# A change to a kernel

A Trainium2 kernel in Tile for eight cores. Each change is traced through the code before it is run; then its result is given, and at the end why.

## The inputs

From the reference program:

~~~python
kernel_name = 'mk_conv_attn_hybrid_d2_conv_nchw256_r2_1ec99b'
~~~

The reference program's inputs, by name, type and shape, before any split over the cores:

~~~text
x: bfloat16 [32, 128, 32, 32]
L0_conv_Wq: bfloat16 [128, 128]
L0_conv_bq: bfloat16 [128]
L0_conv_Wk: bfloat16 [128, 128]
L0_conv_bk: bfloat16 [128]
L0_conv_Wv: bfloat16 [128, 128]
L0_conv_bv: bfloat16 [128]
L1_attn_in_proj_w: bfloat16 [2, 512, 128]
L1_attn_conv_w: bfloat16 [2, 256, 4]
L1_attn_conv_b: bfloat16 [2, 256]
L1_attn_x_proj_w: bfloat16 [2, 48, 256]
L1_attn_dt_proj_w: bfloat16 [2, 256, 16]
L1_attn_dt_proj_b: bfloat16 [2, 256]
L1_attn_A_log: bfloat16 [2, 256, 16]
L1_attn_Dp: bfloat16 [2, 256]
L1_attn_out_proj_w: bfloat16 [2, 128, 256]
L1_attn_ln_g: bfloat16 [128]
L1_attn_ln_b: bfloat16 [128]
L1_attn_w1: bfloat16 [256, 128]
L1_attn_b1: bfloat16 [256]
L1_attn_w2: bfloat16 [128, 256]
L1_attn_b2: bfloat16 [128]
L1_ffn_attention_mask: bfloat16 [8, 1, 1, 2048]
L1_ffn_wr: bfloat16 [128, 1]
L1_ffn_br: bfloat16 [1]
L1_ffn_w1: bfloat16 [128, 512]
L1_ffn_b1: bfloat16 [512]
L1_ffn_w2: bfloat16 [512, 128]
L1_ffn_b2: bfloat16 [128]
~~~

## The kernel

This version passes the check below. Parts that the changes do not touch are left out, as marked.

~~~python
import numpy as np
import concourse.bass as bass
from concourse import mybir
from concourse.kernels.custom_comms.mesh import tile_mesh_allgather_device
F32 = mybir.dt.float32
BF = mybir.dt.bfloat16
ALU = mybir.AluOpType
AF = mybir.ActivationFunctionType
AX = mybir.AxisListType
GROUPS = [list(range(8))]
NB = 4
L = 1024
DS = 16
KK = 511
NDG = 2
# ... lines 16 to 18 left out
def kernel(tc, ins, outs):
    nc = tc.nc
    V, S, G, SY = nc.vector, nc.scalar, nc.gpsimd, nc.sync
    PSUM = bass.MemoryType.PSUM
    out = outs[0]
    import contextlib
    with contextlib.ExitStack() as es:
        cp = es.enter_context(tc.tile_pool(name="const", bufs=1))
        bp = es.enter_context(tc.tile_pool(name="batch", bufs=2))
        wp = es.enter_context(tc.tile_pool(name="work", bufs=1))
        po = es.enter_context(tc.tile_pool(name="po", bufs=2, space=PSUM))
        early = tc.tile_pool(name="early", bufs=1, space=PSUM)
        pe_ = early.__enter__()
        cur = {"pool": pe_, "tag": "w", "bufs": 2}
        def use(pool, tag, bufs):
            cur.update(pool=pool, tag=tag, bufs=bufs)
        def o_f():
            return cur["pool"].tile([128, 512], F32, name="o", tag=cur["tag"], bufs=cur["bufs"])
        def o_b():
            return cur["pool"].tile([128, 8, 128], BF, name="ob", tag=cur["tag"], bufs=cur["bufs"])
        BASE = "natural_log_exp_and_others"
        S.preload_act_table_set(BASE)
        act = S.activation
        cols = {"n": 0.0}
        raw_matmul, raw_transpose = nc.tensor.matmul, nc.tensor.transpose
        class PEng:
            def matmul(self, out, lhsT, rhs, **k):
                cols["n"] += out.free_size() * lhsT.shape[0] / 128.0
                return raw_matmul(out, lhsT=lhsT, rhs=rhs, **k)
            def transpose(self, out, a, b):
                cols["n"] += out.shape[-1]
                return raw_transpose(out, a, b)
        T = PEng()
        def cpy(dst, src):
            return act(dst, src, AF.Copy)
        def load_x(b):
            xb = wp.tile([128, L], BF, name="xb")
            SY.dma_start(out=xb[:], in_=ins["x"][b].rearrange("c h w -> c (h w)"))
            return xb
        xb0 = load_x(0)
        rr = {"n": 0}
        def dma(out, in_):
            rr["n"] += 1
            (SY if rr["n"] % 2 else S).dma_start(out=out, in_=in_)
        eye = np.eye(128, dtype=np.float32)
        tab = nc.inline_tensor(
            np.concatenate([eye, eye - 1.0 / 128.0, np.full((128, 128), 1.0 / 128.0, np.float32), np.ones((128, 128), np.float32)], axis=1),
            name="tab_mats",
        )
        mats = cp.tile([128, 4, 128], BF, name="mats")
        G.dma_start(out=mats[:].rearrange("p a b -> p (a b)"), in_=tab[:, :])
        zeros = cp.tile([128, 128], BF, name="zeros")
        V.memset(zeros[:], 0.0)
        zero = zeros[:]
        ident, cent, avg, ones = (mats[:, i, :] for i in range(4))
        def col(name, ap, k, eng=None):
            raw = cp.tile([128, k], BF, name=name + "_r")
            dma(raw[:], ap)
            t = cp.tile([128, k], F32, name=name)
            V.tensor_copy(t[:], raw[:])
            return t
        def colv(name, vec, k):
            return col(name, vec.rearrange("(k p) -> p k", p=128), k)
        def nat(name, ap, shape, tag=None):
            t = wp.tile(shape, BF, name=name, tag=tag) if tag else cp.tile(shape, BF, name=name)
            dma(t[:], ap)
            return t
        def transposed(dst, srcs, eng=None):
            i = 0
            while i < len(srcs):
                n = min(8, len(srcs) - i)
                o = o_b()
                for k in range(n):
                    rows = srcs[i + k].shape[0]
                    cols = srcs[i + k].shape[1]
                    T.transpose(o[:cols, k, :rows], srcs[i + k], ident[:rows, :rows])
                cpy(dst[:, i:i + n, :], o[:dst.shape[0], :n, :dst.shape[2]])
                i += n
        cdd = [nc.dram_tensor(f"cdd{i}", [16, 1024], BF) for i in range(4)]
        gin = [nc.dram_tensor(f"gin{i}", [128, 1024], BF) for i in range(NB)]
        gout = [nc.dram_tensor(f"gout{i}", [8, 128, 1024], BF) for i in range(NB)]
        wqkv_n = wp.tile([128, 3, 128], BF, name="wqkv_n", tag="hs", bufs=4)
        for i, k in enumerate(("Wq", "Wk", "Wv")):
            dma(wqkv_n[:, i, :], ins["L0_conv_" + k][:, :])
        wqkv = cp.tile([128, 3, 128], BF, name="wqkv")
        transposed(wqkv, [wqkv_n[:, i, :] for i in range(3)])
        bq = colv("bq", ins["L0_conv_bq"][:], 1)
        bk = colv("bk", ins["L0_conv_bk"][:], 1)
        bv = colv("bv", ins["L0_conv_bv"][:], 1)
        bqs = cp.tile([128, 1], F32, name="bqs")
        SC = float(128 ** -0.5)
# ... lines 110 to 219 stand in the diff
        def layernorm(src, emit):
            for h in range(2):
                c = o_f()
                T.matmul(c[:], lhsT=centf[:] if src.dtype == F32 else cent, rhs=src[:, H[h]], start=True, stop=True)
                sq = wp.tile([128, 512], BF, name="sq")
                act(sq[:], c[:], AF.Square)
                yield
                v = o_f()
                T.matmul(v[:], lhsT=avg, rhs=sq[:], start=True, stop=True)
                lv = wp.tile([128, 512], F32, name="lv")
                act(lv[:], v[:], AF.Ln, bias=eps[:, 0:1])
                rs = wp.tile([128, 512], F32, name="rstd")
                act(rs[:], lv[:], AF.Exp, scale=-0.5)
                emit(h, c, rs)
                yield
        def attn(b):
            d = st[b] = {k: {} for k in ("xc", "sz", "dt", "uT", "dg", "yg")}
            xb = xb0 if b == 0 else load_x(b)
            yield
            q = wp.tile([128, L], BF, name="q", tag="s0")
            k = wp.tile([128, L], BF, name="k", tag="s1")
            for i, (dst, bias, sc) in enumerate(((q, bqs, SC), (k, bk, 1.0))):
                for h in range(2):
                    o = o_f()
                    T.matmul(o[:], lhsT=wqkv[:, i, :], rhs=xb[:, H[h]], start=True, stop=True)
                    act(dst[:, H[h]], o[:], AF.Identity, bias=bias[:, 0:1], scale=sc)
                yield
            vT = wp.tile([128, 8, 128], BF, name="vT", tag="s2")
            for h in range(2):
                o = o_f()
                for j in range(4):
                    m = h * 4 + j
                    T.matmul(o[:, j * 128:(j + 1) * 128], lhsT=xb[:, m * 128:(m + 1) * 128], rhs=wqkv[:, 2, :], start=True, stop=True)
                cpy(vT[:, h * 4:h * 4 + 4, :], o[:].rearrange("p (a c) -> p a c", a=4))
            yield
            t0 = bp.tile([128, L], F32, name="t0")
            d["t0"] = t0
            ET = {}
            def finish(nh):
                ob = o_f()
                for m in range(8):
                    T.matmul(ob[:], lhsT=ones, rhs=ET[nh][:, m, :], start=(m == 0), stop=(m == 7))
                rb = wp.tile([128, 512], F32, name="rb", tag="rstd")
                act(rb[:], ob[:], AF.Ln)
                act(rb[:], rb[:], AF.Exp, scale=-1.0)
                yield
                oa = o_f()
                for m in range(8):
                    T.matmul(oa[:], lhsT=vT[:, m, :], rhs=ET[nh][:, m, :], start=(m == 0), stop=(m == 7))
                av = wp.tile([128, 512], F32, name="av", tag="lv")
                V.tensor_tensor(av[:], oa[:], rb[:], op=ALU.mult)
                V.scalar_tensor_tensor(t0[:, H[nh]], av[:], bv[:, 0:1], xb[:, H[nh]], op0=ALU.add, op1=ALU.add)
                yield
            nd = wp.tile([128, 8, 128], BF, name="nd")
            def maxima(nb):
                mx2 = wp.tile([128, 2], F32, name="mx2", bufs=2)
                for h in range(2):
                    o = o_f()
                    T.matmul(o[:], lhsT=q[:, nb * 128:(nb + 1) * 128], rhs=k[:, H[h]], start=True, stop=True)
                    V.reduce_max(mx2[:, h:h + 1], o[:], axis=AX.X)
                nm = wp.tile([128, 1], F32, name="nm", bufs=2)
                V.tensor_reduce(nm[:], mx2[:], op=ALU.max, axis=AX.X, negate=True)
                V.tensor_scalar(nd[:, nb, :], ident, nm[:, 0:1], None, op0=ALU.mult)
            for nb in range(4):
                maxima(nb)
                yield
            for nh in range(2):
                ET[nh] = wp.tile([128, 8, 512], BF, name="ET", tag="et")
                for m in range(8):
                    o = o_f()
                    T.matmul(o[:], lhsT=k[:, m * 128:(m + 1) * 128], rhs=q[:, H[nh]], start=True, stop=False)
                    T.matmul(o[:], lhsT=ones, rhs=nd[:, nh * 4:nh * 4 + 4, :].rearrange("p a c -> p (a c)"), start=False, stop=True)
                    act(ET[nh][:, m, :], o[:], AF.Exp)
                    if m % 2:
                        if nh == 0:
                            maxima(4 + m // 2)
                        yield
                yield from finish(nh)
        def pre0(b):
            d = st[b]
            xp = d["xp"] = [wp.tile([128, L + 4], BF, name=f"xp{r}", tag=f"s{r}") for r in range(2)]
            for r in range(2):
                V.memset(xp[r][:, 0:4], 0.0)
            def emit(h, c, rs):
                V.tensor_tensor(xp[0][:, 4 + h * 512:4 + (h + 1) * 512], c[:], rs[:], op=ALU.mult)
# ... lines 305 to 310 stand in the diff
            pa = bp.tile([128, 4, L], BF, name="pa", bufs=2)
            for t in range(2):
                i = r * 2 + t
                d["xc"][i], d["sz"][i] = pa[:, t, :], pa[:, 2 + t, :]
                for h in range(2):
                    o = o_f()
                    for k in range(4):
                        s0 = 1 + k + h * 512
# ... lines 319 to 337 stand in the diff
            o = o_f()
            for j in range(8):
                for hh in range(2):
                    for t in range(2):
# ... lines 342 to 357 stand in the diff
                d["dt"][i] = dt[:, t, :]
                for h in range(2):
                    o = o_f()
                    T.matmul(o[:], lhsT=dtw[:, i, :], rhs=xd[:16, H[h]], start=True, stop=True)
                    act(dt[:, t, H[h]], o[:], AF.Softplus, bias=dtb[:, i:i + 1])
            S.preload_act_table_set(BASE)
# ... lines 364 to 370 stand in the diff
                    dt[:, t, :].rearrange("p (h j q) -> p h j q", h=2, j=8),
                    pa[:, t, :].rearrange("p (h j q) -> p h j q", h=2, j=8),
                    op=ALU.mult,
                )
            yield
            for t in range(2):
                o = o_b()
                for j in range(8):
                    T.transpose(o[:, j, :], uu[t][:, j * 128:(j + 1) * 128], ident)
                uT = bp.tile([128, 8, 128], BF, name="uT", bufs=4)
                cpy(uT[:], o[:])
                d["uT"][2 * r + t] = uT
                yield
        U = [(b, i, s) for b in range(NB) for i in range(4) for s in range(DS)]
        TOT = len(U)
        cbs, at, bt_, hs_, hc_, yt = {}, {}, {}, {}, {}, {}
        def load_c(n):
            b, i, s = U[n]
            cbs[n // 4] = wp.tile([128, 4, L], BF, name="cb", bufs=2)
            SY.dma_start(out=cbs[n // 4][:], in_=cdd[(b * 2 + i // 2) % 4][s:s + 4, :].partition_broadcast(128))
        def decay(n):
            b, i, s = U[n]
            at[n] = wp.tile([128, L], F32, name="a", bufs=6)
            act(at[n][:], st[b]["dt"][i], AF.Exp, scale=aneg[:, i, s:s + 1])
        def inject(n):
            b, i, s = U[n]
            dg, uT = st[b]["dg"][i // 2], st[b]["uT"][i]
            bt_[n] = pb.tile([128, L], F32, name="bps")
            for j in range(8):
                for h in range(2):
                    c0 = h * 512 + j * 64
                    T.matmul(bt_[n][:, c0:c0 + 64], lhsT=uT[h * 64:h * 64 + 64, j, :], rhs=dg[h * 64:h * 64 + 64, j, :, s], start=True, stop=True)
        def scan(n):
            hs_[n] = wp.tile([128, L], BF, name="hs", bufs=4)
            V.tensor_tensor_scan(hs_[n][:], at.pop(n)[:], bt_.pop(n)[:], 0.0, ALU.mult, ALU.add)
        def weigh(n):
            hc_[n] = wp.tile([128, L], BF, name="hc", bufs=4)
            G.tensor_tensor(hc_[n][:], hs_.pop(n)[:], cbs[n // 4][:, n % 4, :], op=ALU.mult)
        def collect(n):
            b, i, s = U[n]
            d = st[b]
            if s == 0:
                yt[0] = py.tile([128, L], F32, name="y")
                for h in range(2):
                    T.matmul(yt[0][:, H[h]], lhsT=ddp[:, i, :], rhs=d["xc"][i][:, H[h]], start=True, stop=False)
            hc = hc_.pop(n)
            for h in range(2):
                T.matmul(yt[0][:, H[h]], lhsT=ident, rhs=hc[:, H[h]], start=False, stop=(s == DS - 1))
            if s == DS - 1:
                yg = wp.tile([128, L], BF, name=f"yg{i}")
                V.tensor_tensor(yg[:], yt[0][:], d["sz"][i], op=ALU.mult)
                d["yg"][i] = yg
        def keep_warm(want):
            while cols["n"] < want:
                T.matmul(yt[0][:, 0:512], lhsT=zero, rhs=mats[:].rearrange("p a b -> p (a b)"), start=False, stop=False)
        def post_m(b):
            d = st[b]
            m = wp.tile([128, L], BF, name="m", tag="m")
            d["m"] = m
# ... lines 430 to 436 stand in the diff
            d = st[b]
            m = d["m"]
            hn = wp.tile([128, L], BF, name="hn", tag="s0")
            def emit(h, c, rs):
                V.tensor_tensor(hn[:, H[h]], c[:], rs[:], op=ALU.mult)
            yield from layernorm(m, emit)
            hid = [wp.tile([128, L], BF, name=f"hid{k}", tag=("s2", "s5")[k]) for k in range(2)]
# ... lines 444 to 461 stand in the diff
            def emit2(h, c, rs):
                V.tensor_tensor(x2f[:, H[h]], c[:], rs[:], op=ALU.mult)
                G.tensor_copy(x2[:, H[h]], x2f[:, H[h]])
# ... lines 465 to 484 stand in the diff
            G.tensor_tensor(base[:], t1[:], x2f[:], op=ALU.add)
            d["sel"] = (wi, rank, base, x2)
            yield
        def postB(b):
            while fill:
                fill.pop(0)()
            wi, rank, base, x2 = st[b]["sel"]
            fh = wp.tile([128, 4, L], BF, name="fh", tag="et")
# ... lines 493 to 507 stand in the diff
            yield 1
            swb = wp.tile([128, L], BF, name="swb", tag="E")
            for h in range(2):
                o = o_f()
                T.matmul(o[:], lhsT=ones, rhs=swd[:, h * 4:h * 4 + 4, :].rearrange("p a c -> p (a c)"), start=True, stop=True)
                cpy(swb[:, H[h]], o[:])
            yield
            res = wp.tile([128, L], BF, name="res", tag="m")
# ... lines 516 to 524 stand in the diff
            yield
            tile_mesh_allgather_device(tc, gout[b][:, :, :], gin[b][:, :], replica_groups=GROUPS)
            def store():
                for r in range(8):
                    SY.dma_start(out=out[r * NB + b].rearrange("c h w -> c (h w)"), in_=gout[b][r])
            later.append(store)
            yield
        def step(g, *where):
            if where:
                use(*where)
            v = next(g, "end")
            rest["n"] = v if isinstance(v, int) else 0
            rest["hold"] = v == "hold"
# ... lines 538 to 549 stand in the diff
        early.__exit__(None, None, None)
        pb = es.enter_context(tc.tile_pool(name="pb", bufs=2, space=PSUM, reuse_waits="tile"))
        py = es.enter_context(tc.tile_pool(name="py", bufs=1, space=PSUM, reuse_waits="tile"))
        use(po, "o", 2)
        def side(b):
            j = []
# ... lines 556 to 575 stand in the diff
            jobs = []
            for b in range(NB):
                jobs += side(b)
                credit, hold, late_n = 0.0, 0, None
# ... lines 580 to 586 stand in the diff
                            advance(jobs)
                    if not rest["hold"]:
                        for _ in range(2 if n else AHEAD):
                            if made < min(n + AHEAD, TOT - 1) + 1:
                                decay(made)
                                made += 1
                    assert made > n
                    if n + 1 < TOT:
                        inject(n + 1)
                    scan(n)
                    weigh(n)
                    if n % 4 == 0 and n + 4 < TOT:
                        load_c(n + 4)
                    if n >= LATE:
                        collect(n - LATE)
                    credit = min(credit + RATES[b], 3.0)
                    while jobs and credit >= 1.0 and n >= max(jobs[0][0], hold):
                        credit -= 1.0
                        advance(jobs)
                        hold = n + rest["n"]
                    if fill and n % 64 > 3:
                        fill.pop(0)()
                    if later:
                        late_n = late_n or n + 10
                        if n == late_n:
                            later.pop()()
                            late_n = None
                    if n >= LATE and U[n - LATE][2] < DS - 1:
                        keep_warm(2500)
            while jobs:
                if not step(jobs[0][1]):
                    jobs.pop(0)
            while later:
                later.pop()()
            for n in range(TOT - LATE, TOT):
                collect(n)
        with tc.manual_schedule(engines={mybir.EngineType.Activation}):
            for g in (post_m(NB - 1), post(NB - 1), postB(NB - 1)):
                while step(g):
                    pass
            later.pop()()
~~~

## The check

Each version is built for the chip and then run in the instruction-level simulator with its race detector on. The run must end, and the outputs must be finite and agree with the reference within bounds. A version can fail by a data race, a semaphore race, a deadlock, NaN or inf, wrong values, a read of memory that it has not written, or a refusal by the build. The simulator fills memory that was never written with NaN and refuses most reads of bytes that still belong to an earlier tile. Tile gives a tile its slot at its first write; tiles of one tag take their slots in the order in which the code first writes them, while other ready work may be reordered; a deadlock over slots is found when the kernel is built. The race detector takes semaphore waits and drains, with what follows from them, as order. Queue order serves between TensorE's matmuls and transposes, except in the row-tile case below; on another engine it does not order a compute instruction's write after an earlier compute instruction's read, whatever the distance. It also counts as data races, when nothing orders them, two engines on one PSUM bank and 32-partition quadrant, reads included; two matmuls from different row tiles of one tiling mode into one bank and quadrant; and two Pool instructions in which different Q7 cores both read or both write the same 16 partitions, the cores being counted from each operand's start partition. A wait on an engine's compute instruction covers its earlier compute instructions. Most reads of SBUF or PSUM bytes last written under another tensor's name are refused, padding included.

## Change 1, to the kernel above

~~~diff
--- before.py
+++ after.py
@@ -110,110 +110,120 @@
         V.tensor_scalar(bqs[:], bq[:], SC, None, op0=ALU.mult)
         eps = cp.tile([128, 1], F32, name="eps")
         V.memset(eps[:], 1e-5)
-        aneg = b1f = b2f = br = centf = convb = convw = cw = ddp = dgd = dpc = dtb = dtw = f1 = f2 = fb1 = fb2 = identf = lng = negtri = ow = w1g = w2s = wlin = wrb = wrf = xpw = zw = None
-        def prepare():
-            nonlocal aneg, b1f, b2f, br, centf, convb, convw, cw, ddp, dgd, dpc, dtb, dtw, f1, f2, fb1, fb2, identf, lng, negtri, ow, w1g, w2s, wlin, wrb, wrf, xpw, zw
-            centf = cp.tile([128, 128], F32, name="centf")
-            dma(out=centf[:], in_=tab[:, 128:256])
-            identf = cp.tile([128, 128], F32, name="identf")
-            dma(out=identf[:], in_=tab[:, 0:128])
-            convw = cp.tile([128, 4, 4], F32, name="convw")
-            cwr = cp.tile([128, 4, 4], BF, name="cwr")
-            for r in range(2):
-                dma(out=cwr[:, 2 * r:2 * r + 2, :], in_=ins["L1_attn_conv_w"][r].rearrange("(k p) c -> p k c", p=128))
-            V.tensor_copy(convw[:], cwr[:])
-            inp_n = nat("inp_n", ins["L1_attn_in_proj_w"][:, :, :].rearrange("r (k p) c -> p (r k) c", p=128), [128, 8, 128], tag="yg0")
-            cws = wp.tile([128, 16, 128], BF, name="cws", tag="cb", bufs=2)
-            for r in range(2):
-                for t in range(2):
-                    for k in range(4):
-                        G.tensor_scalar(cws[:, (r * 2 + t) * 4 + k, :], inp_n[:, r * 4 + t, :], convw[:, r * 2 + t, k:k + 1], None, op0=ALU.mult)
-            cw = cp.tile([128, 16, 128], BF, name="cw")
-            transposed(cw, [cws[:, i, :] for i in range(16)])
-            zw = cp.tile([128, 4, 128], BF, name="zw")
-            transposed(zw, [inp_n[:, r * 4 + 2 + t, :] for r in range(2) for t in range(2)])
-            xp_n = nat("xp_n", ins["L1_attn_x_proj_w"][:, :, :].rearrange("r e d -> e r d"), [48, 2, 256], tag="yg1")
-            xpw = cp.tile([128, 4, 48], BF, name="xpw")
+        W = {}
+        def w(name, shape, dt=BF):
+            W[name] = cp.tile(shape, dt, name=name)
+            return W[name]
+        def scaled(dst, r):
+            for t in range(2):
+                for k in range(4):
+                    G.tensor_scalar(dst[:, t * 4 + k, :], inp_n[:, r * 4 + t, :], convw[:, r * 2 + t, k:k + 1], None, op0=ALU.mult)
+        inp_n = nat("inp_n", ins["L1_attn_in_proj_w"][:, :, :].rearrange("r (k p) c -> p (r k) c", p=128), [128, 8, 128], tag="x2f")
+        cwr = cp.tile([128, 4, 4], BF, name="cwr")
+        for r in range(2):
+            dma(out=cwr[:, 2 * r:2 * r + 2, :], in_=ins["L1_attn_conv_w"][r].rearrange("(k p) c -> p k c", p=128))
+        xp_n = nat("xp_n", ins["L1_attn_x_proj_w"][:, :, :].rearrange("r e d -> e r d"), [48, 2, 256], tag="yg1")
+        dt_n = wp.tile([128, 4, 16], BF, name="dt_n", tag="yg2")
+        alog = cp.tile([128, 4, 16], BF, name="alog")
+        for r in range(2):
+            dma(out=dt_n[:, 2 * r:2 * r + 2, :], in_=ins["L1_attn_dt_proj_w"][r].rearrange("(k p) c -> p k c", p=128))
+            dma(out=alog[:, 2 * r:2 * r + 2, :], in_=ins["L1_attn_A_log"][r].rearrange("(k p) c -> p k c", p=128))
+        centf = cp.tile([128, 128], F32, name="centf")
+        dma(out=centf[:], in_=tab[:, 128:256])
+        convb = col("convb", ins["L1_attn_conv_b"][:, :].rearrange("r (k p) -> p (r k)", p=128), 4)
+        dtb = col("dtb", ins["L1_attn_dt_proj_b"][:, :].rearrange("r (k p) -> p (r k)", p=128), 4)
+        convw = cp.tile([128, 4, 4], F32, name="convw")
+        V.tensor_copy(convw[:], cwr[:])
+        cws0 = wp.tile([128, 8, 128], BF, name="cws0", tag="E")
+        scaled(cws0, 0)
+        cw = cp.tile([128, 16, 128], BF, name="cw")
+        zw = cp.tile([128, 4, 128], BF, name="zw")
+        xpw = cp.tile([128, 4, 48], BF, name="xpw")
+        dtw = cp.tile([16, 4, 128], BF, name="dtw")
+        aneg = cp.tile([128, 4, 16], F32, name="aneg")
+        dgd = [nc.dram_tensor(f"dgd{i}", [128, 8, 1024], BF) for i in range(NDG)]
+        ddp = cp.tile([128, 4, 128], BF, name="ddp")
+        mask = cp.tile([128, 64], BF, name="mask")
+        V.tensor_tensor(mask[:], mats[:, 0, 0:64], mats[:, 0, 64:128], op=ALU.add)
+        def prep_a():
+            yield
             transposed(xpw, [xp_n[:, r, t * 128:(t + 1) * 128] for r in range(2) for t in range(2)])
-            dt_n = wp.tile([128, 4, 16], BF, name="dt_n", tag="m")
-            for r in range(2):
-                dma(out=dt_n[:, 2 * r:2 * r + 2, :], in_=ins["L1_attn_dt_proj_w"][r].rearrange("(k p) c -> p k c", p=128))
-            dtw = cp.tile([16, 4, 128], BF, name="dtw")
+            act(aneg[:], alog[:], AF.Exp)
+            V.tensor_scalar(aneg[:], aneg[:], -1.0, None, op0=ALU.mult)
+            yield
             transposed(dtw, [dt_n[:, i, :] for i in range(4)])
             yield
-            convb = col("convb", ins["L1_attn_conv_b"][:, :].rearrange("r (k p) -> p (r k)", p=128), 4)
-            dtb = col("dtb", ins["L1_attn_dt_proj_b"][:, :].rearrange("r (k p) -> p (r k)", p=128), 4)
-            dpc = col("dpc", ins["L1_attn_Dp"][:, :].rearrange("r (k p) -> p (r k)", p=128), 4)
+            transposed(cw[:, 0:8, :], [cws0[:, i, :] for i in range(8)])
+            yield
+        def prep_b():
             zt = wp.tile([128, 1024], BF, name="zt", tag="t1")
             V.memset(zt[:], 0.0)
-            dgd = [nc.dram_tensor(f"dgd{i}", [128, 8, 1024], BF) for i in range(NDG)]
             for i in range(NDG):
                 SY.dma_start(out=dgd[i][:, :, :], in_=zt[:].unsqueeze(1).to_broadcast([128, 8, 1024]))
-            yield
-            alog = cp.tile([128, 4, 16], BF, name="alog")
-            for r in range(2):
-                dma(out=alog[:, 2 * r:2 * r + 2, :], in_=ins["L1_attn_A_log"][r].rearrange("(k p) c -> p k c", p=128))
-            aneg = cp.tile([128, 4, 16], F32, name="aneg")
-            act(aneg[:], alog[:], AF.Exp)
-            V.tensor_scalar(aneg[:], aneg[:], -1.0, None, op0=ALU.mult)
-            br = cp.tile([128, 1], F32, name="br")
+            dpc = col("dpc", ins["L1_attn_Dp"][:, :].rearrange("r (k p) -> p (r k)", p=128), 4)
+            for i in range(4):
+                G.tensor_scalar(ddp[:, i, :], ident, dpc[:, i:i + 1], None, op0=ALU.mult)
+            cws1 = wp.tile([128, 8, 128], BF, name="cws1", tag="E")
+            scaled(cws1, 1)
+            W["cws1"] = cws1
+            transposed(zw, [inp_n[:, r * 4 + 2 + t, :] for r in range(2) for t in range(2)])
+            yield
+        def prep_c():
+            transposed(cw[:, 8:16, :], [W["cws1"][:, i, :] for i in range(8)])
+            yield
+        def prep_d():
+            identf = w("identf", [128, 128], F32)
+            dma(out=identf[:], in_=tab[:, 0:128])
             brr = cp.tile([128, 1], BF, name="brr")
             dma(out=brr[:], in_=ins["L1_ffn_br"][:].partition_broadcast(128))
-            V.tensor_copy(br[:], brr[:])
-            yield
+            nt = np.zeros((128, 1024 + 896), np.float32)
+            for p in range(128):
+                nt[p, : 896 + p] = -1e-30
+            ntab = nc.inline_tensor(nt, name="tab_tri")
+            G.dma_start(out=w("negtri", [128, 1920])[:], in_=ntab[:, :])
+            op_n = nat("op_n", ins["L1_attn_out_proj_w"][:, :, :].rearrange("r c d -> c r d"), [128, 2, 256], tag="yg2")
+            w1_n = nat("w1_n", ins["L1_attn_w1"][:, :].rearrange("(k p) c -> p k c", p=128), [128, 2, 128], tag="yg3")
+            w2_n = nat("w2_n", ins["L1_attn_w2"][:, :], [128, 256], tag="x2")
+            lnb_r = cp.tile([128, 1], BF, name="lnb_r")
+            dma(out=lnb_r[:], in_=ins["L1_attn_ln_b"][:].rearrange("(k p) -> p k", p=128))
+            W["f1"] = nat("f1", ins["L1_ffn_w1"][:, :], [128, 512])
+            W["f2"] = nat("f2", ins["L1_ffn_w2"][:, :].rearrange("(k p) c -> p k c", p=128), [128, 4, 128])
+            wr = nat("wr", ins["L1_ffn_wr"][:, :], [128, 1])
+            yield 2
+            V.tensor_copy(w("br", [128, 1], F32)[:], brr[:])
             lng = colv("lng", ins["L1_attn_ln_g"][:], 1)
             b1 = colv("b1", ins["L1_attn_b1"][:], 2)
             b2 = colv("b2", ins["L1_attn_b2"][:], 1)
-            fb1 = colv("fb1", ins["L1_ffn_b1"][:], 4)
-            fb2 = colv("fb2", ins["L1_ffn_b2"][:], 1)
-            op_n = nat("op_n", ins["L1_attn_out_proj_w"][:, :, :].rearrange("r c d -> c r d"), [128, 2, 256], tag="yg2")
-            ow = cp.tile([128, 4, 128], BF, name="ow")
-            transposed(ow, [op_n[:, r, t * 128:(t + 1) * 128] for r in range(2) for t in range(2)])
-            w1_n = nat("w1_n", ins["L1_attn_w1"][:, :].rearrange("(k p) c -> p k c", p=128), [128, 2, 128], tag="yg3")
+            W["fb1"] = colv("fb1", ins["L1_ffn_b1"][:], 4)
+            W["fb2"] = colv("fb2", ins["L1_ffn_b2"][:], 1)
+            wrf = w("wrf", [128, 1], F32)
+            V.tensor_copy(wrf[:], wr[:])
+            V.tensor_scalar(w("wrb", [128, 128], F32)[:], ones, wrf[:, 0:1], None, op0=ALU.mult)
+            transposed(w("ow", [128, 4, 128]), [op_n[:, r, t * 128:(t + 1) * 128] for r in range(2) for t in range(2)])
+            yield
             w1t = cp.tile([128, 2, 128], BF, name="w1t")
             transposed(w1t, [w1_n[:, i, :] for i in range(2)])
-            w2_n = nat("w2_n", ins["L1_attn_w2"][:, :], [128, 256], tag="x2")
             w2t = cp.tile([128, 2, 128], BF, name="w2t")
             transposed(w2t, [w2_n[:, i * 128:(i + 1) * 128] for i in range(2)])
-            lnb_r = cp.tile([128, 1], BF, name="lnb_r")
-            dma(out=lnb_r[:], in_=ins["L1_attn_ln_b"][:].rearrange("(k p) -> p k", p=128))
-            b1f = cp.tile([128, 2], F32, name="b1f")
+            yield
+            b1f = w("b1f", [128, 2], F32)
             o = o_f()
             for k in range(2):
                 T.matmul(o[:, k:k + 1], lhsT=w1t[:, k, :], rhs=lnb_r[:], start=True, stop=True)
             V.tensor_tensor(b1f[:], o[:, 0:2], b1[:], op=ALU.add)
-            w1g = cp.tile([128, 2, 128], BF, name="w1g")
-            V.tensor_scalar(w1g[:], w1t[:], lng[:, 0:1], None, op0=ALU.mult)
+            V.tensor_scalar(w("w1g", [128, 2, 128])[:], w1t[:], lng[:, 0:1], None, op0=ALU.mult)
             o = o_f()
             for k in range(2):
                 T.matmul(o[:, :128], lhsT=w1_n[:, k, :], rhs=w2t[:, k, :], start=(k == 0), stop=(k == 1))
-            wlin = cp.tile([128, 128], BF, name="wlin")
-            V.tensor_scalar(wlin[:], o[:, :128], lng[:, 0:1], 0.01, op0=ALU.mult, op1=ALU.mult)
+            V.tensor_scalar(w("wlin", [128, 128])[:], o[:, :128], lng[:, 0:1], 0.01, op0=ALU.mult, op1=ALU.mult)
             b1h = cp.tile([128, 2], BF, name="b1h")
             V.tensor_copy(b1h[:], b1f[:])
+            yield
             o = o_f()
             for k in range(2):
                 T.matmul(o[:, 0:1], lhsT=w2t[:, k, :], rhs=b1h[:, k:k + 1], start=(k == 0), stop=(k == 1))
-            b2f = cp.tile([128, 1], F32, name="b2f")
-            V.scalar_tensor_tensor(b2f[:], o[:, 0:1], 0.01, b2[:], op0=ALU.mult, op1=ALU.add)
-            w2s = cp.tile([128, 2, 128], BF, name="w2s")
-            V.tensor_scalar(w2s[:], w2t[:], 0.99, None, op0=ALU.mult)
-            f1 = nat("f1", ins["L1_ffn_w1"][:, :], [128, 512])
-            f2 = nat("f2", ins["L1_ffn_w2"][:, :].rearrange("(k p) c -> p k c", p=128), [128, 4, 128])
-            wr = nat("wr", ins["L1_ffn_wr"][:, :], [128, 1])
-            wrf = cp.tile([128, 1], F32, name="wrf")
-            V.tensor_copy(wrf[:], wr[:])
-            wrb = cp.tile([128, 128], F32, name="wrb")
-            V.tensor_scalar(wrb[:], ones, wrf[:, 0:1], None, op0=ALU.mult)
-            ddp = cp.tile([128, 4, 128], BF, name="ddp")
-            for i in range(4):
-                V.tensor_scalar(ddp[:, i, :], ident, dpc[:, i:i + 1], None, op0=ALU.mult)
-            nt = np.zeros((128, 1024 + 896), np.float32)
-            for p in range(128):
-                nt[p, : 896 + p] = -1e-30
-            ntab = nc.inline_tensor(nt, name="tab_tri")
-            negtri = cp.tile([128, 1920], BF, name="negtri")
-            G.dma_start(out=negtri[:], in_=ntab[:, :])
+            V.scalar_tensor_tensor(w("b2f", [128, 1], F32)[:], o[:, 0:1], 0.01, b2[:], op0=ALU.mult, op1=ALU.add)
+            V.tensor_scalar(w("w2s", [128, 2, 128])[:], w2t[:], 0.99, None, op0=ALU.mult)
             yield
         H = [slice(0, 512), slice(512, 1024)]
         st, fill, later = {}, [], []
@@ -305,6 +315,15 @@
             yield from layernorm(d["t0"], emit)
             G.tensor_copy(xp[1][:, 4:4 + L], xp[0][:, 4 + L - 1:3:-1])
             yield from direction(b, 0)
+        def gate(b, r):
+            xp = st[b]["xp"][r]
+            for t in range(2):
+                for h in range(2):
+                    o = o_f()
+                    T.matmul(o[:], lhsT=zw[:, r * 2 + t, :], rhs=xp[:, 4 + h * 512:4 + (h + 1) * 512], start=True, stop=True)
+                    act(st[b]["sz"][2 * r + t][:, H[h]], o[:], AF.Silu)
+            S.preload_act_table_set(BASE)
+            yield
         def direction(b, r):
             d = st[b]
             xp = d["xp"][r]
@@ -319,19 +338,16 @@
                         T.matmul(o[:], lhsT=cw[:, i * 4 + k, :], rhs=xp[:, s0:s0 + 512], start=(k == 0), stop=(k == 3))
                     act(pa[:, t, H[h]], o[:], AF.Silu, bias=convb[:, i:i + 1])
                 yield "hold"
-            for t in range(2):
-                for h in range(2):
-                    o = o_f()
-                    T.matmul(o[:], lhsT=zw[:, r * 2 + t, :], rhs=xp[:, 4 + h * 512:4 + (h + 1) * 512], start=True, stop=True)
-                    act(pa[:, 2 + t, H[h]], o[:], AF.Silu)
-            S.preload_act_table_set(BASE)
-            yield
+            first = b == 0 and r == 0
+            if not first:
+                yield from gate(b, r)
+            ev = V.tensor_copy if first else cpy
             xd = wp.tile([48, L], BF, name="xd")
             for h in range(2):
                 o = o_f()
                 for t in range(2):
                     T.matmul(o[:48, :], lhsT=xpw[:, r * 2 + t, :], rhs=pa[:, t, H[h]], start=(t == 0), stop=(t == 1))
-                cpy(xd[:, H[h]], o[:48, :])
+                ev(xd[:, H[h]], o[:48, :])
             cd = cdd[(b * 2 + r) % 4]
             SY.dma_start(out=cd[:, :], in_=xd[32:48, :])
             yield
@@ -342,16 +358,26 @@
                         c0 = hh * 512 + j * 64
                         T.matmul(o[hh * 64:hh * 64 + 64, j * 16:(j + 1) * 16], lhsT=pa[:, t, c0:c0 + 64], rhs=xpw[:, r * 2 + t, 16:32], start=(t == 0), stop=(t == 1))
             bt = wp.tile([128, 8, 16], BF, name="bt", bufs=2)
-            cpy(bt[:], o[:, :128].rearrange("p (j s) -> p j s", j=8))
-            dd = dgd[(b * 2 + r) % NDG]
-            for hh in range(2):
-                base = dd[hh * 64:hh * 64 + 64, :, 0:16]
-                diag = bass.AP(tensor=base.tensor, offset=base.offset, ap=[[8192 + 16, 64], [1024, 8], [1, 16]])
-                SY.dma_start(out=diag, in_=bt[hh * 64:hh * 64 + 64, :, :])
-            yield
+            ev(bt[:], o[:, :128].rearrange("p (j s) -> p j s", j=8))
             dg = bp.tile([128, 8, 64, 16], BF, name="dg")
             d["dg"][r] = dg
-            SY.dma_start(out=dg[:].rearrange("p j q s -> p (j q s)"), in_=dd[:, :, :].rearrange("p j f -> p (j f)"))
+            if first:
+                yield
+                for c in range(4):
+                    (V if c < 2 else G).tensor_tensor(
+                        dg[:, :, :, 4 * c:4 * c + 4],
+                        bt[:, :, 4 * c:4 * c + 4].unsqueeze(2).to_broadcast([128, 8, 64, 4]),
+                        mask[:].unsqueeze(1).unsqueeze(3).to_broadcast([128, 8, 64, 4]),
+                        op=ALU.mult,
+                    )
+            else:
+                dd = dgd[(b * 2 + r) % NDG]
+                for hh in range(2):
+                    base = dd[hh * 64:hh * 64 + 64, :, 0:16]
+                    diag = bass.AP(tensor=base.tensor, offset=base.offset, ap=[[8192 + 16, 64], [1024, 8], [1, 16]])
+                    SY.dma_start(out=diag, in_=bt[hh * 64:hh * 64 + 64, :, :])
+                yield
+                SY.dma_start(out=dg[:].rearrange("p j q s -> p (j q s)"), in_=dd[:, :, :].rearrange("p j f -> p (j f)"))
             dt = bp.tile([128, 2, L], BF, name="dt", bufs=2)
             for t in range(2):
                 i = r * 2 + t
@@ -364,7 +390,7 @@
             yield 2
             uu = []
             for t in range(2):
-                u = wp.tile([128, L], BF, name="u", tag="s5" if t == 0 else "s0")
+                u = wp.tile([128, L], BF, name="u", tag="s5" if t == 0 else "s2")
                 uu.append(u)
                 V.tensor_tensor(
                     u[:].rearrange("p (j h q) -> p h j q", h=2, j=8),
@@ -430,7 +456,7 @@
             for h in range(2):
                 o = o_f()
                 for i in range(4):
-                    T.matmul(o[:], lhsT=ow[:, i, :], rhs=d["yg"][i][:, H[h]], start=(i == 0), stop=(i == 3))
+                    T.matmul(o[:], lhsT=W["ow"][:, i, :], rhs=d["yg"][i][:, H[h]], start=(i == 0), stop=(i == 3))
                 cpy(m[:, H[h]], o[:])
             yield
         def post(b):
@@ -444,18 +470,18 @@
             for k in range(2):
                 for h in range(2):
                     o = o_f()
-                    T.matmul(o[:], lhsT=w1g[:, k, :], rhs=hn[:, H[h]], start=True, stop=True)
-                    act(hid[k][:, H[h]], o[:], AF.Relu, bias=b1f[:, k:k + 1])
+                    T.matmul(o[:], lhsT=W["w1g"][:, k, :], rhs=hn[:, H[h]], start=True, stop=True)
+                    act(hid[k][:, H[h]], o[:], AF.Relu, bias=W["b1f"][:, k:k + 1])
                 yield
             t1 = wp.tile([128, L], F32, name="t1")
             for h in range(2):
                 o = o_f()
-                T.matmul(o[:], lhsT=identf[:], rhs=d["t0"][:, H[h]], start=True, stop=False)
+                T.matmul(o[:], lhsT=W["identf"][:], rhs=d["t0"][:, H[h]], start=True, stop=False)
                 T.matmul(o[:], lhsT=ident, rhs=m[:, H[h]], start=False, stop=False)
-                T.matmul(o[:], lhsT=wlin[:], rhs=hn[:, H[h]], start=False, stop=False)
+                T.matmul(o[:], lhsT=W["wlin"][:], rhs=hn[:, H[h]], start=False, stop=False)
                 for k in range(2):
-                    T.matmul(o[:], lhsT=w2s[:, k, :], rhs=hid[k][:, H[h]], start=False, stop=(k == 1))
-                act(t1[:, H[h]], o[:], AF.Identity, bias=b2f[:, 0:1])
+                    T.matmul(o[:], lhsT=W["w2s"][:, k, :], rhs=hid[k][:, H[h]], start=False, stop=(k == 1))
+                act(t1[:, H[h]], o[:], AF.Identity, bias=W["b2f"][:, 0:1])
                 yield
             x2 = wp.tile([128, L], BF, name="x2")
             x2f = wp.tile([128, L], F32, name="x2f")
@@ -465,20 +491,20 @@
             yield from layernorm(t1, emit2)
             o = o_f()
             for j in range(8):
-                T.matmul(o[:, j:j + 1], lhsT=x2f[:, j * 128:(j + 1) * 128], rhs=wrf[:], start=True, stop=True)
+                T.matmul(o[:, j:j + 1], lhsT=x2f[:, j * 128:(j + 1) * 128], rhs=W["wrf"][:], start=True, stop=True)
             wi = wp.tile([128, 8], F32, name="wi")
             cpy(wi[:], o[:, :8])
             yield
             wb = wp.tile([128, L], F32, name="wb", tag="wb")
             for h in range(2):
                 o = o_f()
-                T.matmul(o[:], lhsT=wrb[:], rhs=x2f[:, H[h]], start=True, stop=True)
+                T.matmul(o[:], lhsT=W["wrb"][:], rhs=x2f[:, H[h]], start=True, stop=True)
                 cpy(wb[:, H[h]], o[:])
             yield
             rank = wp.tile([128, 8], F32, name="rank")
             junk = wp.tile([128, L], BF, name="junk", tag="E")
             def count(j):
-                V.scalar_tensor_tensor(junk[:], wb[:], wi[:, j:j + 1], negtri[:, 896 - 128 * j:896 - 128 * j + L], op0=ALU.subtract, op1=ALU.is_gt, accum_out=rank[:, j:j + 1])
+                V.scalar_tensor_tensor(junk[:], wb[:], wi[:, j:j + 1], W["negtri"][:, 896 - 128 * j:896 - 128 * j + L], op0=ALU.subtract, op1=ALU.is_gt, accum_out=rank[:, j:j + 1])
             for j in range(8):
                 fill.append(lambda j=j: count(j))
             base = wp.tile([128, L], BF, name="base", tag="s3")
@@ -493,15 +519,15 @@
             for k in range(4):
                 for h in range(2):
                     o = o_f()
-                    T.matmul(o[:], lhsT=f1[:, k * 128:(k + 1) * 128], rhs=x2[:, H[h]], start=True, stop=True)
-                    act(fh[:, k, H[h]], o[:], AF.Gelu_apprx_tanh, bias=fb1[:, k:k + 1])
+                    T.matmul(o[:], lhsT=W["f1"][:, k * 128:(k + 1) * 128], rhs=x2[:, H[h]], start=True, stop=True)
+                    act(fh[:, k, H[h]], o[:], AF.Gelu_apprx_tanh, bias=W["fb1"][:, k:k + 1])
                 if k == 1:
                     yield "hold"
             S.preload_act_table_set(BASE)
             sel = wp.tile([128, 8], F32, name="sel")
             V.tensor_scalar(sel[:], rank[:], KK - 0.5, None, op0=ALU.is_lt)
             sw = wp.tile([128, 8], F32, name="sw")
-            V.scalar_tensor_tensor(sw[:], wi[:], br[:, 0:1], sel[:], op0=ALU.add, op1=ALU.mult)
+            V.scalar_tensor_tensor(sw[:], wi[:], W["br"][:, 0:1], sel[:], op0=ALU.add, op1=ALU.mult)
             swd = wp.tile([128, 8, 128], BF, name="swd", tag="s5")
             for j in range(8):
                 V.tensor_scalar(swd[:, j, :], ident, sw[:, j:j + 1], None, op0=ALU.mult)
@@ -516,9 +542,9 @@
             for h in range(2):
                 o = o_f()
                 for k in range(4):
-                    T.matmul(o[:], lhsT=f2[:, k, :], rhs=fh[:, k, H[h]], start=(k == 0), stop=(k == 3))
+                    T.matmul(o[:], lhsT=W["f2"][:, k, :], rhs=fh[:, k, H[h]], start=(k == 0), stop=(k == 3))
                 yw = wp.tile([128, 512], BF, name="yw", bufs=2)
-                V.scalar_tensor_tensor(yw[:], o[:], fb2[:, 0:1], swb[:, H[h]], op0=ALU.add, op1=ALU.mult)
+                V.scalar_tensor_tensor(yw[:], o[:], W["fb2"][:, 0:1], swb[:, H[h]], op0=ALU.add, op1=ALU.mult)
                 V.tensor_tensor(res[:, H[h]], yw[:], base[:, H[h]], op=ALU.add)
                 yield
             SY.dma_start(out=gin[b][:, :], in_=res[:])
@@ -538,12 +564,16 @@
             return v != "end"
         rest = {"n": 0}
         EO, EW = (pe_, "eo", 4), (pe_, "w", 2)
-        prep, a0 = prepare(), attn(0)
-        while step(a0, *EO):
-            step(prep, *EW)
-        while step(prep, *EW):
-            pass
-        with tc.manual_schedule(engines={mybir.EngineType.Activation}):
+        ALL = {mybir.EngineType.PE, mybir.EngineType.DVE, mybir.EngineType.Activation, mybir.EngineType.Pool}
+        with tc.manual_schedule(engines=ALL):
+            prep, a0 = prep_a(), attn(0)
+            n = 0
+            while step(a0, *EO):
+                n += 1
+                if n > 2:
+                    step(prep, *EW)
+            while step(prep, *EW):
+                pass
             p0 = pre0(0)
             while step(p0, *EO):
                 pass
@@ -556,20 +586,24 @@
             if b > 0:
                 j.append((64 * b + 3, post_m(b - 1)))
                 j.append((0, post(b - 1)))
+            if b == 0:
+                j += [(0, prep_b()), (0, gate(0, 0)), (0, prep_c())]
             j.append((0, direction(b, 1)))
+            if b == 0:
+                j.append((0, prep_d()))
             if b > 0:
                 j.append((0, postB(b - 1)))
             if b + 1 < NB:
                 j.append((0, attn(b + 1)))
                 j.append((0, pre0(b + 1)))
             return j
-        RATES = [0.9, 1.25, 1.25, 1.1]
+        RATES = [1.15, 1.25, 1.25, 1.1]
         AHEAD, LATE = 5, 3
         def advance(jobs):
             if not step(jobs[0][1]):
                 jobs.pop(0)
         with contextlib.ExitStack() as ms:
-            ms.enter_context(tc.manual_schedule(engines={mybir.EngineType.PE, mybir.EngineType.DVE, mybir.EngineType.Activation, mybir.EngineType.Pool}))
+            ms.enter_context(tc.manual_schedule(engines=ALL))
             load_c(0)
             made = 0
             inject(0)
@@ -580,7 +614,7 @@
                 for n in range(64 * b, 64 * b + 64):
                     cols["n"] = 0.0
                     if n % 64 == 32 - AHEAD - 1:
-                        while jobs and jobs[0][1].__name__ in ("post_m", "post", "direction"):
+                        while jobs and jobs[0][1].__name__ not in ("prep_d", "postB", "attn", "pre0"):
                             advance(jobs)
                     if n % 64 == 64 - AHEAD - 1 and b + 1 < NB:
                         while jobs and True:
~~~

### Trace

1. The hunks in order.
- Setup: `prepare()` splits into inline loads and `prep_a` to `prep_d`. Late weights go into dict `W`. `inp_n` moves to tag "x2f", `dt_n` to "yg2", and `cws0`/`cws1` to "E". `mask` [128,64] is new. `ddp` moves from V to G.
- `gate(b, r)` is cut out of `direction`, and batch 0 direction 0 skips it.
- `direction`: for `first`, evacuations go to V and `dg` is built by V and G instead of through `dgd`.
- `u` for t=1 moves from "s0" to "s2".
- `post_m`, `post` and `postB` read `W[...]`.
- Driver: all four compute engines are under manual order early. Jobs gain prep and gate entries, the rate becomes 1.15, and the forced-advance filter changes.

2. Names. Does any reader use a name that no longer exists? `centf`, `convb`, `dtb`, `cw`, `zw`, `xpw`, `dtw`, `aneg`, `dgd`, `ddp` and `mask` are locals of `kernel`, so the closures see them. `ow`, `w1g`, `b1f`, `identf`, `wlin`, `w2s`, `b2f`, `wrf`, `wrb`, `negtri`, `f1`, `fb1`, `br`, `f2` and `fb2` are all put in `W` by `prep_d` and read as `W["..."]`. Every key matches.

3. When does `prep_d` run, and are its keys present for their readers? At n=26 (32-5-1) the loop forces everything whose name is not in `("prep_d", "postB", "attn", "pre0")`, so `prep_b`, `gate`, `prep_c` and `direction` are finished and `prep_d` is at the head. At n=59, `while jobs and True` drains the rest. `post_m(0)` starts at n=67, so `W["ow"]` is set.

4. Tag "yg2": can `op_n` come after batch 0's yg2? That would close a cycle, because yg2 is released only by `post_m(0)`, which needs `ow`, which needs `op_n`. `collect` writes yg2 for unit 47, at n=50. `op_n` is loaded in the first step of `prep_d`, at about n=26, and `ow` is transposed in the second step after `yield 2`, by about n=30. Its forerunner `dt_n` was read in `prep_a`. For yg3, `w1_n` is last read a few steps later and `collect` writes yg3 at n=66, after the drain at 59. For yg1, `xp_n` is read in `prep_a` and `collect` writes yg1 at n=34. No cycle forms.

5. Do the readers of deferred weights come too early?
- `ddp`: `collect(0)` runs at n=3. At n=0 credit is 1.15, so the first `prep_b` step runs and writes `ddp` and `zw`. The Pool write is earlier in code than the PE read.
- `sz[0]`: `collect(15)` runs at n=18. `prep_b` ends at n=1 and `gate(0,0)` writes all four halves at n=2, so the read follows.
- `cw[:, 8:16]`: `prep_c` is ahead of `direction(0,1)` in the list. `direction(0,0)` uses index i*4+k for i=0,1, so 0 to 7, which `prep_a` filled before `p0`.
- `aneg`: filled in `prep_a`, and the first `decay` is in the main loop.

6. Does `gate(0,0)` still find xp[0]? It lies in "s0". The old `u` for t=1 would have taken s0 before the gate, but now it takes "s2". The next s0 writer is q in `attn(1)`, which comes after `prep_d`. In "s2" the order is vT(0), u(0,0), u(0,1), vT(1), u(1,0), hid0 of `post(0)`, u(1,1). Each is last read before the next is written in code: hid0 is read by the t1 matmuls inside `post`, ahead of `direction(1,1)`. In the tail, hid0 follows all the u tiles.

7. Tag "E": `cws0` is read by the `prep_a` transposes, `cws1` is written in `prep_b` and read in `prep_c`, and junk comes in `post(0)`. Tag "x2f": `inp_n` is last read in `prep_b` and x2f comes in `post(0)`. Tag "t1": `zt` is read by the two zero-fill DMAs long before t1. Tag "x2": `w2_n` is consumed in `prep_d`.

8. Is the direct `dg` the same tensor? `mask[p,q]` = eye[p,q] + eye[p,64+q], which is 1 exactly when q = p mod 64. The product gives dg[p,j,q,s] = bt[p,j,s] at q = p mod 64 and 0 elsewhere. The DMA path places bt at row step 8192+16, meaning column 16·p' + s of each j block, for p' = p mod 64. Both agree. The chunks c=0..3 cover s=0..15 fully, so no byte is unwritten. Three free dims match those of the existing `u` multiply, and all operands are in SBUF, as GpSimd needs. V and G write disjoint s ranges. The Pool operands start at partition 0, so each Q7 core keeps its own 16 partitions.

9. Does `dgd` hold zeros at its first use? The first diagonal write is now in `direction(0,1)` into dgd[1], and batch 1 direction 0 uses dgd[0]. `prep_b` emits both zero fills earlier. The same diagonal positions are rewritten each time, so the zeros around them stay.

10. PSUM. Early there are "eo" 4, "w" 2 and `po` 2 banks, so 8; later `pb` 4, `py` 2 and `po` 2, so 8. `transposed` writes one [128,8,128] bf16 tile of 2 KiB, one bank; sixteen cw blocks went in two groups and now go as 8 and 8. Even unit-step counts satisfy the pairwise write rule that the Trainium skill's PSUM page gives for 2-byte transposes. In `layernorm`, c is read by `emit` after v is allocated; in "eo" with 4 slots, or "o" with 2, c and v both fit. `prep_a` runs on "w" only, so it cannot take a slot that `attn` holds.

11. SBUF bytes. Constants: 2304 for the first group, 8800 for inline weights with `mask`, 10880 for `prep_d` and `dpc`: 21984. Batch: 8192+16384+32768+8192+8192 = 73728. Work, with a 24576, cb 16384, four yg 8192, et 8192, hs 8192, hc 8192 and the rest: about 116544. The sum is 212256 against about 208 KiB, the usable size on the Trainium skill's SBUF page. The 128 bytes of `mask` are the only growth, and about 600 bytes remain.

12. Manual order on four engines early: can a slot wait point forward? Within `attn` and `prep_a` each tile's last reader precedes the next write of its tag: ET[1] comes after `finish(0)`, rb after rstd's last reader. Waits point backward only.

13. Pacing in the main loop: `made` must exceed n. Five decays are made at n=0 and two per trip after that. `yield "hold"` in `direction(0,1)` stops decays for one or two trips at rate 1.15, and the lead of 5 covers that. decay(32) is due at n=27, one trip after the forced advance. load_c(32) at n=28 follows the cdd[1] write. pa(1,0) needs pa(0,0) free, at n=34 (collect(31)); `pre0(1)` starts after about 26 steps from n=26, near n=50.

14. Activation tables. `gate` issues its Silus and then `preload_act_table_set(BASE)` in one step, so no decay falls between. In `first`, Softplus is still followed by a BASE preload before any Exp.

15. Weighing. No fault was met. The tightest places are the SBUF sum with about 600 bytes left and the order of `op_n` against yg2. The riskiest new access is `collect` reading `sz[0]` at n=18, which `j += [(0, prep_b()), (0, gate(0, 0)), (0, prep_c())]` with rate 1.15 closes at n=2. The forecast is that the version passes.

Verdict before the run: it passes the check (chance of passing: 83 in 100).

### Result

The version passed the check.

## Why change 1 passed

A near version deadlocked:

~~~text
concourse.bass_interp.DeadlockException: Deadlock detected!
Tile xb_4114 (needed by I-4115, InstDMACopy from kernel.py::56) is waiting for a slot of tag 'xb' (without tag= or offset=, a tile's tag is its name) of pool 'work' (bufs=1); all of that tag's slots are held by xb_1427.
Tile u_551 (needed by I-552, InstTensorTensor from kernel.py::395) is waiting for a slot of tag 's0' of pool 'work' (bufs=1); all of that tag's slots are held by xp0_433.
Tile cb_776 (needed by I-777, InstDMACopy from kernel.py::416) is waiting for a slot of tag 'cb' (without tag= or offset=, a tile's tag is its name) of pool 'work' (bufs=2); all of that tag's slots are held by cb_585, cb_635.
[cut]
~~~

From that version to this one:

~~~diff
--- before.py
+++ after.py
@@ -391,5 +391,5 @@
             uu = []
             for t in range(2):
-                u = wp.tile([128, L], BF, name="u", tag="s5" if t == 0 else "s0")
+                u = wp.tile([128, L], BF, name="u", tag="s5" if t == 0 else "s2")
                 uu.append(u)
                 V.tensor_tensor(
~~~

The change defers the z-gate of batch 0, direction 0: `direction(0,0)` runs whole before the main loop, and `gate(0, 0)`, still a reader of `xp[0]` (tag "s0"), comes later as a job. Whatever takes "s0" in between must wait for that reader, which in the main loop's manual order stands behind `inject(0)`, whose PSUM tile reuses the early pool's banks. The line that keeps this right is `tag="s5" if t == 0 else "s2"`. "s2" last held `vT` of `attn(0)`, read in `finish` before `pre0(0)` begins.

The near version differs only in that tag, "s0". Its message names the pair: `u_551` waits for "s0", held by `xp0_433`. The slot frees only after the gate's matmuls, queued on PE behind the transposes of `u`, which need `u`; this is the cycle, and the `xb` and `cb` waits likely follow from it.

In the kernel before the change, "s0" was safe because `direction` issued its z matmuls before writing `u`. The rule, from the message and the code, is that a tag with one slot admits a new tile only when the old one's readers are done, and a manually ordered engine cannot bring a later reader forward within its region. The deadlock arises while building, so nothing reaches a chip.

The trace in hindsight. Step 6 decided it: it asks whether the gate still finds xp[0] and closes on the move of `u` to "s2".

Step 3's "At n=59" is false, and step 4's "after the drain at 59" with it: 64-5-1 is 58.

Step 4's "at about n=26" is false: at 1.15 credit per trip `direction(0,1)` ends at n=13 and `prep_d` loads `op_n` at n=14, still before yg2 at n=50. Step 3's "`prep_d` is at the head" at n=26 is false for the same reason: `prep_d` ends at n=19, and `attn(1)` is at the head.

Step 13's "near n=50" is false: by the same count `pre0(1)` starts at n=38, and pa(1,0) still comes after n=34. Lines 580-586 stand in the diff, so these counts use the whole loop. Step 13's "two per trip after that" is false as well: two is the most, and the limit `min(n + AHEAD, TOT - 1) + 1` admits one per trip from n=2 on, except to catch up after a hold.

The pass settles the doubts over the SBUF sum and yg2 for the build and the simulator.

To carry over. When a reader is moved to a later job under manual engine order, list every tile of its operand's tag written between the old and new place; with one slot, any such tile needed ahead of the reader closes a cycle.
